# A change to a kernel

A Trainium2 kernel in raw Bass. Each change is traced through the code before it is run; then its result is given, and at the end why.

## The inputs

From the reference program:

~~~python
kernel_name = 'mk_conv_seq_d2_conv_nchw128_54ff0b'
~~~

The reference program's inputs, by name, type and shape:

~~~text
x: float32 [8, 128, 64, 64]
L0_conv_qkv_w: float32 [384, 128]
L0_conv_proj_w: float32 [128, 128]
L0_conv_attn_gn_g: float32 [128]
L0_conv_attn_gn_b: float32 [128]
L0_conv_he_dw_w: float32 [384, 1, 3, 3]
L0_conv_he_gn1_g: float32 [384]
L0_conv_he_gn1_b: float32 [384]
L0_conv_he_pw_w: float32 [384, 384]
L0_conv_he_gn2_g: float32 [384]
L0_conv_he_gn2_b: float32 [384]
L0_conv_alpha: float32 [1]
L0_conv_ffn_w1: float32 [256, 128]
L0_conv_ffn_gn1_g: float32 [256]
L0_conv_ffn_gn1_b: float32 [256]
L0_conv_ffn_w2: float32 [128, 256]
L0_conv_ffn_gn2_g: float32 [128]
L0_conv_ffn_gn2_b: float32 [128]
L1_conv_Wq: float32 [16, 128]
L1_conv_bq: float32 [16]
L1_conv_Wk: float32 [16, 128]
L1_conv_bk: float32 [16]
L1_conv_Wv: float32 [128, 128]
L1_conv_bv: float32 [128]
L1_conv_Wo: float32 [128, 128]
L1_conv_bo: float32 [128]
L1_conv_gamma: float32 [1]
~~~

## The kernel

This version passes the check below. Parts that the changes do not touch are left out, as marked.

~~~python
import concourse.bass as bass
from concourse import mybir
from contextlib import ExitStack
import numpy as np
B, C, H, W = 8, 128, 64, 64
N1 = H * W
HH = H // 2
N0 = HH * HH
NH, HD = 8, 16
KEEP = N0 // 2
NT = N0 // 128
PAIRS = NH // 2
R = 16
MT1 = N1 // 128
NCH = N1 // 512
TERMS = [(0, 0), (0, 1), (1, 0), (1, 1), (0, 2), (2, 0)]
KS = 16 * len(TERMS)
KA = KS + 3
COUNTS = 6
NA = 5
BISECT = 32
AIM = KEEP - 4
SLOPE = 6266.0
HALF = 0.02
V_AG, V_AB, V_H1G, V_H1B, V_H2G, V_H2B, V_F1G, V_F1B, V_F2G, V_F2B = 0, 1, 2, 5, 8, 11, 14, 16, 18, 19
V_BQK, V_BV, V_BO, V_ALPHA, V_GAMMA, NVEC = 20, 21, 22, 23, 24, 25
GN_CH = [4, 12, 12, 8, 4]
GN_BLK = [1, 3, 3, 2, 1]
GN_G = [V_AG, V_H1G, V_H2G, V_F1G, V_F2G]
GN_B = [V_AB, V_H1B, V_H2B, V_F1B, V_F2B]
GN_IND = [0, 1, 1, 4, 0]
class Chain:
    def __init__(self, eng, sem):
        self.eng, self.sem, self.n = eng, sem, 0
        eng.sem_clear(sem)
    def did(self, ins):
        self.n += 1
        ins.then_inc(self.sem, 1)
        return ins
    def wait(self):
        self.eng.wait_ge(self.sem, self.n)
    def link(self, ins):
        self.did(ins)
        self.wait()
def dwt_attention_kernel(nc, x, qkvT, projT, dw, pwT, w1T, w2T, qk1T, wv, woT, vec, cst, cstT, out,
                         images=B, taps=None):
    fp32, bf16, u32 = mybir.dt.float32, mybir.dt.bfloat16, mybir.dt.uint32
    ALU, ACT, AX = mybir.AluOpType, mybir.ActivationFunctionType, mybir.AxisListType
    ctx = ExitStack()
    with ctx:
        def sb(name, shape, dt=fp32):
            return ctx.enter_context(nc.sbuf_tensor(name, shape, dt))
        def sem(name):
            return ctx.enter_context(nc.semaphore(name))
        scr0 = nc.dram_tensor("scr0", [3, 2, 128, N0], bf16, kind="Internal").ap()
        scr1 = nc.dram_tensor("scr1", [3, 128, N0], bf16, kind="Internal").ap()
# ... lines 57 to 65 left out
        w_vo = sb("w_vo", [128, 128])
        vecs = sb("vecs", [128, NVEC])
        gbo = sb("gbo", [128, 1])
        cons = sb("cons", [128, 128 + 8 + 7 + 6 * 32])
        ident = cons[:, 0:128]
        headind = cons[:, 128:136]
        window = cons[:, 136:143]
        inds = cons[:, 143:].rearrange("p (k g) -> p k g", g=32)
        indT = sb("indT", [32, 6, 128])
        identb = sb("identb", [128, 128], bf16)
        mhalf = sb("mhalf", [128, 128])
        diag = sb("diag", [128, 27, 128])
        Xin = sb("Xin", [128, N1])
        X1 = sb("X1", [128, N1])
        arena = sb("arena", [128, 2 * NT, N0])
        QPKP = sb("QPKP", [128, 2, NH, N0], bf16)
        QP, KP = QPKP[:, 0], QPKP[:, 1]
        LL = sb("LL", [128, N0])
        PAD = sb("PAD", [128, 3, HH + 2, HH + 2])
        VT = sb("VT", [128, NT, NH, HD + 1])
        O = sb("O", [128, NT, NH, HD])
        JA = sb("JA", [128, 2, N0])
        JD = sb("JD", [128, 2, N0])
        SUM = sb("SUM", [128, 2, NT])
        CA = sb("CA", [128, 2, NT])
        CD = sb("CD", [128, 2, NT])
        TE = sb("TE", [128, 2, 2, NT])
        BR = sb("BR", [128, 2, 2, 2, NT])
        MK = sb("MK", [128, 2, 2, NT], u32)
        MK2 = sb("MK2", [128, 2, NT], u32)
        E2 = sb("E2", [128, 2, NT])
        DD = sb("DD", [128, 2, 2, NT])
        DR = sb("DR", [128, 2, NT])
        TN = sb("TN", [128, 2, NT])
        M8 = sb("M8", [128, 2, NT, 8])
        OH = sb("OH", [128, 2, NT, 7])
        PM = sb("PM", [128, 2, NT, 7])
        TS = sb("TS", [128, 2, NT])
        TR = sb("TR", [128, 2, NT])
        TP = sb("TP", [128, 2, 3, NT], bf16)
        TPT = sb("TPT", [24, 2, 128], bf16)
        FOUND = sb("FOUND", [128, 2, 1])
        FOUNDI = sb("FOUNDI", [1, 1], mybir.dt.int32)
        RO = sb("RO", [128, NT])
        SSM = sb("SSM", [128, 128])
        RN = sb("RN", [128, 128])
        BN = sb("BN", [128, 16, 6])
        MV = sb("MV", [128, 3, 2])
        ST = sb("ST", [128, 3, 2])
        GG = sb("GG", [32, 2])
        GV = sb("GV", [32, 2])
        SC = sb("SC", [128, 3])
        SH = sb("SH", [128, 3])
        SM = sb("SM", [128, 3])
        MX = sb("MX", [128, 4, NCH])
        MM = sb("MM", [128, 4])
        MR = sb("MR", [128, 4])
        MP = sb("MP", [128, 3, 4], bf16)
        MPT = sb("MPT", [12, 128], bf16)
        RD = sb("RD", [128, 4])
        JAb = JA[:, :, :].rearrange("p a n -> p (a n)").bitcast(bf16).rearrange("p (a n) -> p a n", n=N0)
        JDb = JD[:, :, :].rearrange("p a n -> p (a n)").bitcast(bf16).rearrange("p (a n) -> p a n", n=N0)
        flat = arena[:, :, :].rearrange("p a n -> p (a n)")
        DW = flat[:, 0:4 * N0].rearrange("p (k n) -> p k n", k=4)
        UU = flat[:, 4 * N0:8 * N0].rearrange("p (k n) -> p k n", k=4)
        SQ = flat[:, 8 * N0:10 * N0]
        QK = flat[:, 10 * N0:12 * N0]
        PT = flat[:, 12 * N0:15 * N0].bitcast(bf16).rearrange("p (a n) -> p a n", a=3)
        RE = flat[:, 0:2 * N0].rearrange("p (k c) -> p k c", c=128)
        OC = flat[:, 0:N0]
        Y = flat[:, N0:4 * N0].rearrange("p (k n) -> p k n", k=3)
        DL = flat[:, 4 * N0:8 * N0].rearrange("p (k n) -> p k n", k=4)
        IW = flat[:, 8 * N0:12 * N0].rearrange("p (k n) -> p k n", k=4)
        IX = flat[:, 12 * N0:16 * N0].rearrange("p (k n) -> p k n", k=4)
        HF = flat[:, 0:8 * N0].rearrange("p (o n) -> p o n", o=2)
        F2 = flat[:, 8 * N0:12 * N0]
        Q1 = flat[:, 12 * N0:13 * N0]
        PT1 = flat[:, 13 * N0:15 * N0].bitcast(bf16)[:, 0:3 * N0].rearrange("p (a n) -> p a n", a=3)
        V1 = flat[:, 0:MT1 * 129].rearrange("p (m c) -> p m c", c=129)
        P1 = flat[:, 5 * N0:7 * N0].rearrange("p (k n) -> p k n", n=512)
        ON = flat[:, 7 * N0:7 * N0 + 512].rearrange("p (i c) -> p i c", c=128)
        YO = flat[:, 8 * N0:9 * N0].rearrange("p (k n) -> p k n", n=512)
        QP1 = QPKP[:, 0].rearrange("p h n -> p (h n)")[:, 0:N1]
        KP1 = QPKP[:, 1].rearrange("p h n -> p (h n)")[:, 0:N1]
        PS = ctx.enter_context(nc.psum_tensor("PS", [128, 8, 512], fp32))
        def bank2(k):
            return PS[:, 2 * k:2 * k + 2, :].rearrange("p a n -> p (a n)")
        NWT = 13
        names = """w ws wvo cst xin dwt ll pad qk sq qkc ss ssm re rb qkn p0 r1 p1 p2 scrw qp v vt
          S eva evd t ca cd tp tt tpt qt st e p pv o apair dpair ot oc pj fnd fsum g1 g2 g3 g4 g5 dll cv y pw dl iw x1 xfree
          f1 hc ge f2 f2c f2n x2 q1 q1c p10 r11 p11 p12 scrw1 qp1 v1p v1c m mr mp mt mpt mq st1 e1 pv1 pvd on nt y1 out
          enda endd dset dimg dpr dch dgn pimg poolset""".split()
        s = {n: sem("s_" + n) for n in names}
        block = ctx.enter_context(nc.Block())
        @block.sync
        def _(sp):
            for dst, src in ((w_qkv, qkvT), (w_proj, projT), (w_dw, dw), (w_pw, pwT), (w_1, w1T), (w_2, w2T),
                             (w_qk1, qk1T), (w_v, wv), (w_oT, woT), (vecs, vec), (cons, cst), (indT, cstT)):
                sp.dma_start(dst[:], src).then_inc(s["w"], 16)
            with sp.Fori(0, images) as b:
                sp.wait_ge(s["xfree"], b + 1)
                sp.dma_start(Xin[:, :], x[bass.ds(b, 1)].rearrange("a c n -> c (a n)")).then_inc(s["xin"], 16)
                sp.wait_ge(s["p2"], b + 1)
                for a in range(3):
                    sp.dma_start(scr0[a].rearrange("q p n -> p q n"),
                                 PT[:, a, :].rearrange("p (q n) -> p q n", q=2)).then_inc(s["scrw"], 16)
                sp.wait_ge(s["scrw"], (b + 1) * 48)
                for j, (tq, tk) in enumerate(TERMS):
                    for w, (t, dst) in enumerate(((tq, QP), (tk, KP))):
                        sp.dma_start(dst[16 * j:16 * j + 16], scr0[t, w].rearrange("(h d) n -> d h n", d=HD))\
                            .then_inc(s["qp"], 16)
                with sp.Fori(0, PAIRS) as pr:
                    for hh in range(2):
                        sp.wait_ge(s["tpt"], (b * PAIRS + pr) * 2 + hh + 1)
                        for a in range(3):
                            sp.dma_start(QP[KS + a:KS + a + 1, bass.ds(pr * 2 + hh, 1), :].rearrange("p h (i n) -> p (h i) n", n=128),
                                         TPT[8 * a:8 * a + 8, hh, :]).then_inc(s["qt"], 16)
                sp.wait_ge(s["p12"], b + 1)
                for a in range(3):
                    sp.dma_start(scr1[a], PT1[:, a, :]).then_inc(s["scrw1"], 16)
                sp.wait_ge(s["scrw1"], (b + 1) * 48)
                for j, (tq, tk) in enumerate(TERMS):
                    for w, (t, dst) in enumerate(((tq, QP1), (tk, KP1))):
                        sp.dma_start(dst[16 * j:16 * j + 16].rearrange("p (j n) -> p j n", j=4),
                                     scr1[t].rearrange("(j s) n -> s j n", s=32)[16 * w:16 * w + 16]).then_inc(s["qp1"], 16)
                def max_rows(j, k):
                    sp.wait_ge(s["mpt"], k)
                    for a in range(3):
                        sp.dma_start(QP1[KS + a:KS + a + 1, bass.ds(j * 512, 512)].rearrange("p (i n) -> p i n", n=128),
                                     MPT[4 * a:4 * a + 4, :]).then_inc(s["mq"], 16)
                def store(j, k):
                    sp.wait_ge(s["y1"], k)
                    sp.dma_start(out[bass.ds(b, 1), :, bass.ds(j * 512, 512)].rearrange("a c n -> c (a n)"),
                                 YO[:, 0, :]).then_inc(s["out"], 16)
                max_rows(0, b * NCH + 1)
                with sp.Fori(0, NCH - 1) as j:
                    max_rows(j + 1, b * NCH + j + 2)
                    store(j, b * NCH + j + 1)
                store(NCH - 1, b * NCH + NCH)
            sp.wait_ge(s["out"], (images * NCH + 1) * 16)
        @block.tensor
        def _(pe):
            mm = nc.tensor.matmul
            def gn(b, g, n):
                pe.wait_ge(s["g1"], b * 5 + g + 1)
                for k in range(n):
                    last = mm(PS[0:32, 7, 0:2], inds[:, GN_IND[g] + k, :], ST[:, k, :], start=(k == 0), stop=(k == n - 1))
                last.then_inc(s["g2"], 1)
                pe.wait_ge(s["g4"], b * 5 + g + 1)
                for k in range(n):
                    last = mm(PS[:, 7, 8 + 2 * k:10 + 2 * k], indT[:, GN_IND[g] + k, :], GG[:, :], start=True, stop=True)
                last.then_inc(s["g5"], 1)
# ... lines 218 to 221 left out
            with pe.Fori(0, images) as b:
# ... lines 223 to 248 left out
                with pe.Fori(0, PAIRS) as pr:
                    P = b * PAIRS + pr
# ... lines 251 to 314 left out
                for k in range(16):
                    o, ch = divmod(k, 8)
                    if k >= 6:
                        pe.wait_ge(s["hc"], b * 16 + k - 5)
                    mm(PS[:, k % 6, :], w_1[:, 128 * o:128 * o + 128], X1[:, 512 * ch:512 * ch + 512],
                       start=True, stop=True).then_inc(s["f1"], 1)
                gn(b, 3, 2)
                for ch in range(8):
                    pe.wait_ge(s["ge"], b * 8 + 2 * (ch // 2) + 2)
                    if ch >= 6:
                        pe.wait_ge(s["f2c"], b * 8 + ch - 5)
                    for o in range(2):
                        last = mm(PS[:, ch % 6, :], w_2[:, o, :], HF[:, o, 512 * ch:512 * ch + 512], start=(o == 0), stop=(o == 1))
                    last.then_inc(s["f2"], 1)
                gn(b, 4, 1)
                pe.wait_ge(s["x2"], (b + 1) * 4)
                for j in range(4):
                    for h in range(2):
                        last = mm(PS[32 * j:32 * j + 32, h, :], w_qk1[:, :], X1[:, j * N0 + 512 * h:j * N0 + 512 * h + 512],
                                  start=True, stop=True, tile_position=(0, 32 * j))
                last.then_inc(s["q1"], 1)
                for k in range(8):
                    if k >= 4:
                        pe.wait_ge(s["v1c"], b * 8 + k - 3)
                    for m in range(4):
                        mt = 4 * k + m
                        last = mm(PS[:, 2 + k % 4, 128 * m:128 * m + 128], X1[:, 128 * mt:128 * mt + 128], w_vo[:, :],
                                  start=True, stop=True)
                    last.then_inc(s["v1p"], 1)
                pe.wait_ge(s["qp1"], (b + 1) * 192)
                pe.wait_ge(s["q1c"], b + 1)
                pe.wait_ge(s["v1c"], (b + 1) * 8)
                def maxima(j, k, base):
                    i, ch = divmod(k, NCH)
                    if k >= 3 or not isinstance(j, int):
                        pe.wait_ge(s["mr"], base + max(k - 2, 0))
                    mm(PS[:, k % 3, :], QP1[0:KS, bass.ds(j * 512 + 128 * i, 128)], KP1[0:KS, 512 * ch:512 * ch + 512],
                       start=True, stop=True).then_inc(s["m"], 1)
                def maxrow(k):
                    pe.wait_ge(s["mp"], k)
                    mm(PS[0:12, 3, 0:128], MP[:, :, :].rearrange("p a i -> p (a i)"), identb[:, :],
                       start=True, stop=True).then_inc(s["mt"], 1)
                def turn(k):
                    pe.wait_ge(s["on"], k)
                    for i in range(4):
                        last = mm(PS[:, 3, 128 * i:128 * i + 128], ON[:, i, :], ident, start=True, stop=True)
                    last.then_inc(s["nt"], 1)
                def chunk(j, more):
                    J = b * NCH + j
                    pe.wait_ge(s["mq"], (J + 1) * 48)
                    done = 0
                    for mt in range(MT1 + 1):
                        if mt < MT1:
                            if mt >= 2:
                                pe.wait_ge(s["e1"], J * MT1 + mt - 1)
                            mm(PS[:, 4 + mt % 2, :], KP1[0:KA, 128 * mt:128 * mt + 128], QP1[0:KA, bass.ds(j * 512, 512)],
                               start=True, stop=True).then_inc(s["st1"], 1)
                            if more:
                                while done < min(32, (mt + 1) * 4 // 3):
                                    maxima(j + 1, done, (J + 1) * 32)
                                    done += 1
                            if more and mt == 28:
                                maxrow(J + 2)
                        if mt >= 1:
                            m = mt - 1
                            pe.wait_ge(s["e1"], J * MT1 + m + 1)
                            if m == 0:
                                pe.wait_ge(s["on"], J + 1)
                            for i in range(4):
                                last = mm(PS[:, 6 + i // 2, 136 * (i % 2):136 * (i % 2) + 129], P1[:, m % 4, 128 * i:128 * i + 128],
                                          V1[:, m, :], start=(m == 0 and i % 2 == 0), stop=(m == MT1 - 1),
                                          skip_group_check=True)
                            last.then_inc(s["pv1"], 1)
                    if more:
                        pe.wait_ge(s["mpt"], J + 2)
                    turn(J + 2)
                for k in range(32):
                    maxima(0, k, b * NCH * 32)
                maxrow(b * NCH + 1)
                with pe.Fori(0, NCH - 1) as j:
                    chunk(j, True)
                chunk(NCH - 1, False)
        @block.scalar
        def _(act):
            A = nc.scalar.activation
            act.wait_ge(s["wvo"], 1)
            A(w_vo[:, :], PS[:, 0, 0:128], ACT.Copy).then_inc(s["ws"], 1)
            act.wait_ge(s["dset"], DSET)
            act.sem_inc(s["enda"], 1)
            act.sem_inc(s["apair"], 1)
            with act.Fori(0, images) as b:
                for k in range(4):
                    act.wait_ge(s["dwt"], b * 4 + k + 1)
                    if k == 0:
                        A(LL[:, :], UU[:, 0, :], ACT.Copy, scale=0.5).then_inc(s["ll"], 1)
                    else:
                        A(PAD[:, k - 1, 1:HH + 1, 1:HH + 1], UU[:, k, :].rearrange("p (y x) -> p y x", x=HH), ACT.Copy,
                          scale=0.5).then_inc(s["pad"], 1)
                act.wait_ge(s["qk"], b + 1)
                qk_ps = PS[:, 0:4, :].rearrange("p a n -> p (a n)")
                A(SQ, qk_ps, ACT.Square).then_inc(s["sq"], 1)
                A(QK, qk_ps, ACT.Copy).then_inc(s["qkc"], 1)
                act.wait_ge(s["v"], b + 1)
                for h in range(2):
                    last = A(VT[:, 4 * h:4 * h + 4, :, 0:HD], PS[:, h, :].rearrange("p (m h d) -> p m h d", h=NH, d=HD), ACT.Copy)
                last.then_inc(s["vt"], 1)
                act.wait_ge(s["qkn"], b + 1)
                A(PT[:, 0, :], QK, ACT.Copy).then_inc(s["p0"], 1)
                act.wait_ge(s["r1"], b + 1)
                A(PT[:, 1, :], QK, ACT.Copy).then_inc(s["p1"], 1)
                with act.Fori(0, PAIRS) as pr:
                    P = b * PAIRS + pr
# ... lines 427 to 440 left out
                    for hh in range(2):
                        act.wait_ge(s["tt"], P * 2 + hh + 1)
                        A(TPT[:, hh, :], PS[0:24, 7, 0:128], ACT.Copy).then_inc(s["tpt"], 1)
                        for mt in range(NT):
                            n = hh * NT + mt
                            act.wait_ge(s["st"], P * 2 * NT + n + 1)
                            if n >= 2:
                                act.wait_ge(s["p"], P * 2 * NT + n - 1)
                            A(JA[:, mt % 2, :], bank2(mt % 2), ACT.Exp, scale=0.25).then_inc(s["e"], 1)
                    act.wait_ge(s["e"], P * 2 * NT + 2 * NT)
                    act.sem_inc(s["apair"], 1)
                act.wait_ge(s["ot"], b + 1)
                A(OC, bank2(0), ACT.Copy).then_inc(s["oc"], 1)
                act.wait_ge(s["cst"], b * 5 + 2)
                for k in range(3):
                    A(Y[:, k, :], bank2(k), ACT.Silu, scale=SC[:, k:k + 1], bias=SH[:, k:k + 1]).then_inc(s["y"], 1)
                act.wait_ge(s["cst"], b * 5 + 3)
                for k in range(3):
                    A(DL[:, 1 + k, :], bank2(k), ACT.Identity, scale=SC[:, k:k + 1], bias=SH[:, k:k + 1]).then_inc(s["dl"], 1)
                for k in range(16):
                    o, ch = divmod(k, 8)
                    act.wait_ge(s["f1"], b * 16 + k + 1)
                    A(HF[:, o, 512 * ch:512 * ch + 512], PS[:, k % 6, :], ACT.Copy).then_inc(s["hc"], 1)
                act.wait_ge(s["cst"], b * 5 + 4)
                for q in range(4):
                    for o in range(2):
                        v = HF[:, o, N0 * q:N0 * q + N0]
                        A(v, v, ACT.Gelu, scale=SC[:, o:o + 1], bias=SH[:, o:o + 1]).then_inc(s["ge"], 1)
                for ch in range(8):
                    act.wait_ge(s["f2"], b * 8 + ch + 1)
                    A(F2[:, 512 * ch:512 * ch + 512], PS[:, ch % 6, :], ACT.Copy).then_inc(s["f2c"], 1)
                act.wait_ge(s["cst"], b * 5 + 5)
                for q in range(4):
                    v = F2[:, N0 * q:N0 * q + N0]
                    A(v, v, ACT.Identity, scale=SC[:, 0:1], bias=SH[:, 0:1]).then_inc(s["f2n"], 1)
                act.wait_ge(s["q1"], b + 1)
                A(Q1, bank2(0), ACT.Identity, bias=vecs[:, V_BQK:V_BQK + 1]).then_inc(s["q1c"], 1)
                act.wait_ge(s["q1c"], b + 1)
                A(PT1[:, 0, :], Q1, ACT.Copy).then_inc(s["p10"], 1)
                for k in range(8):
                    act.wait_ge(s["v1p"], b * 8 + k + 1)
                    A(V1[:, 4 * k:4 * k + 4, 0:128], PS[:, 2 + k % 4, :].rearrange("p (m c) -> p m c", c=128), ACT.Copy)\
                        .then_inc(s["v1c"], 1)
                    if k == 3:
                        act.wait_ge(s["r11"], b + 1)
                        A(PT1[:, 1, :], Q1, ACT.Copy).then_inc(s["p11"], 1)
                def maxrow(k):
                    act.wait_ge(s["mt"], k)
                    A(MPT[:, :], PS[0:12, 3, 0:128], ACT.Copy).then_inc(s["mpt"], 1)
                def chunk(j, more):
                    J = b * NCH + j
                    for mt in range(MT1):
                        act.wait_ge(s["st1"], J * MT1 + mt + 1)
                        act.wait_ge(s["pv1"], J * MT1 + mt + 1)
                        A(P1[:, mt % 4, :], PS[:, 4 + mt % 2, :], ACT.Exp, scale=0.25).then_inc(s["e1"], 1)
                        if more and mt == 28:
                            maxrow(J + 2)
                maxrow(b * NCH + 1)
                with act.Fori(0, NCH - 1) as j:
                    chunk(j, True)
                chunk(NCH - 1, False)
                act.wait_ge(s["e1"], (b + 1) * NCH * MT1)
                act.sem_inc(s["enda"], 1)
        @block.vector
        def _(dve):
            V = nc.vector
            def stats_to_channels(ch, g, b, n):
# ... lines 508 to 514 left out
                ch.link(V.tensor_tensor(GV[:, 0:1], GG[:, 1:2], GV[:, 0:1], ALU.subtract))
                V.tensor_scalar(GV[:, 0:1], GV[:, 0:1], 0.0, 1e-6, ALU.max, ALU.add).then_inc(s["g3"], 1)
                dve.wait_ge(s["g5"], b * 5 + g + 1)
                bc = PS[:, 7, 8:8 + 2 * n].rearrange("p (k t) -> p k t", t=2)
                ch.link(V.tensor_tensor(SC[:, 0:n], bc[:, :, 1], vecs[:, GN_G[g]:GN_G[g] + n], ALU.mult))
                ch.link(V.tensor_tensor(SM[:, 0:n], bc[:, :, 0], SC[:, 0:n], ALU.mult))
                V.tensor_tensor(SH[:, 0:n], vecs[:, GN_B[g]:GN_B[g] + n], SM[:, 0:n],
                                ALU.subtract).then_inc(s["cst"], 1)
                dve.wait_ge(s["cst"], b * 5 + g + 1)
            ch = Chain(dve, s["dset"])
            ch.did(V.memset(VT[:, :, :, HD:HD + 1], 1.0))
            ch.did(V.memset(QPKP[KS:KA, 1], 1.0))
            ch.did(V.memset(PAD[:, :, :, :], 0.0))
            ch.did(V.memset(mhalf[:, :], -0.5))
            dve.sem_inc(s["xfree"], 1)
            dve.sem_inc(s["endd"], 1)
            dve.sem_inc(s["dpair"], 1)
            dve.sem_inc(s["on"], 1)
            dve.sem_inc(s["pv1"], 4)
            dve.sem_inc(s["out"], 16)
            dve.wait_ge(s["w"], 16 * 12)
            ch.did(V.tensor_copy(identb[:, :], ident))
            for t in range(27):
                ch.did(V.tensor_scalar(diag[:, t, :], ident, w_dw[:, t:t + 1], None, ALU.mult))
            for c, n in ((V_AG, 2), (V_F2G, 2), (V_H2G, 6)):
                ch.did(V.tensor_scalar(vecs[:, c:c + n], vecs[:, c:c + n], 0.1, None, ALU.mult))
            ch.wait()
            ch.did(V.tensor_scalar(vecs[:, V_H2G:V_H2G + 6], vecs[:, V_H2G:V_H2G + 6], vecs[:, V_ALPHA:V_ALPHA + 1], None, ALU.mult))
            dve.wait_ge(s["ws"], 1)
            ch.link(V.tensor_tensor(gbo[:, :], PS[:, 1, 0:1], vecs[:, V_BO:V_BO + 1], ALU.add))
            ch.link(V.tensor_tensor(gbo[:, :], gbo[:, :], vecs[:, V_GAMMA:V_GAMMA + 1], ALU.mult))
            assert ch.n == DSET, ch.n
            with dve.Fori(0, images) as b:
                ch = Chain(dve, s["dimg"])
                dve.wait_ge(s["ss"], b + 1)
                V.tensor_scalar(SSM[:, :], PS[:, 4, 0:128], 1e-24, None, ALU.max).then_inc(s["ssm"], 1)
                dve.wait_ge(s["rb"], b + 1)
                dve.wait_ge(s["qkc"], b + 1)
                V.tensor_tensor(QK, QK, PS[:, 4:8, :].rearrange("p a n -> p (a n)"), ALU.mult).then_inc(s["qkn"], 1)
                dve.wait_ge(s["p0"], b + 1)
                V.tensor_tensor(QK, QK, PT[:, 0, :], ALU.subtract).then_inc(s["r1"], 1)
                dve.wait_ge(s["p1"], b + 1)
                V.tensor_tensor(PT[:, 2, :], QK, PT[:, 1, :], ALU.subtract).then_inc(s["p2"], 1)
                with dve.Fori(0, PAIRS) as pr:
                    P = b * PAIRS + pr
# ... lines 560 to 572 left out
                    def count(hh, k):
                        for i in range(NA, NT):
                            m = (2 * k + hh) * (NT - NA) + i - NA
                            if m >= 4:
                                dve.wait_ge(s["cd"], P * 2 * COUNTS * (NT - NA) + m - 3)
                            V.tensor_scalar(JDb[:, m % 4, :], arena[:, hh * NT + i, :], TE[:, hh, 0, i:i + 1], None,
                                            ALU.is_ge, ALU.add, accum_out=CD[:, hh, i:i + 1]).then_inc(s["cd"], 1)
                    def excess(hh, k):
                        dve.wait_ge(s["ca"], (P * 2 * COUNTS + 2 * k + hh + 1) * NA)
                        dve.wait_ge(s["cd"], (P * 2 * COUNTS + 2 * k + hh + 1) * (NT - NA))
                        cp.did(V.tensor_scalar(TE[:, hh, 1, 0:NA], CA[:, hh, 0:NA], -0.5, float(KEEP - AIM), ALU.mult, ALU.add))
                        cp.link(V.tensor_scalar(TE[:, hh, 1, NA:NT], CD[:, hh, NA:NT], float(-AIM), None, ALU.add))
# ... lines 585 to 610 left out
                    def top8(hh, i):
                        z = JD[:, i % 2, :]
                        cp.link(V.scalar_tensor_tensor(z, arena[:, hh * NT + i, :], TE[:, hh, 0, i:i + 1],
                                                       arena[:, hh * NT + i, :], ALU.is_ge, ALU.subtract, reverse1=True))
                        cp.did(V.max(M8[:, hh, i, :], z))
# ... lines 616 to 662 left out
                    def mask(hh, mt):
                        n = hh * NT + mt
                        dve.wait_ge(s["e"], P * 2 * NT + n + 1)
                        V.scalar_tensor_tensor(arena[:, n, :], bank2(mt % 2), 0.0, JA[:, mt % 2, :], ALU.is_ge, ALU.mult)\
                            .then_inc(s["p"], 1)
                    def heads_out(hh):
                        dve.wait_ge(s["pv"], P * 2 + hh + 1)
                        sums = PS[:, 6, 0:17 * NT].rearrange("p (i d) -> p i d", d=17)
                        cp.link(V.reciprocal(RO[:, :], sums[:, :, 16]))
                        V.tensor_tensor(O[:, :, bass.ds(pr * 2 + hh, 1), :].rearrange("p i h d -> p i (h d)"), sums[:, :, 0:16],
                                        RO[:, :].unsqueeze(2).to_broadcast([128, NT, 16]), ALU.mult).then_inc(s["o"], 1)
# ... lines 674 to 695 left out
                stats_to_channels(ch, 0, b, 1)
                V.tensor_scalar(DL[:, 0, :], bank2(1), SC[:, 0:1], SH[:, 0:1], ALU.mult, ALU.add).then_inc(s["dll"], 1)
                dve.wait_ge(s["dll"], b + 1)
                for g, src in ((1, "cv"), (2, "pw")):
# ... lines 700 to 716 left out
                for k in range(16):
                    o, c8 = divmod(k, 8)
                    dve.wait_ge(s["hc"], b * 16 + k + 1)
                    ch.did(V.bn_stats(BN[:, k, :], HF[:, o, 512 * c8:512 * c8 + 512]))
                ch.wait()
# ... lines 722 to 724 left out
                for k in range(8):
                    dve.wait_ge(s["f2c"], b * 8 + k + 1)
                    ch.did(V.bn_stats(BN[:, k, :], F2[:, 512 * k:512 * k + 512]))
                ch.wait()
                ch.did(V.bn_aggr(MV[:, 0, :], BN[:, 0:8, :].rearrange("p a s -> p (a s)")))
                stats_to_channels(ch, 4, b, 1)
                for q in range(4):
                    dve.wait_ge(s["f2n"], b * 4 + q + 1)
                    v = X1[:, N0 * q:N0 * q + N0]
                    V.tensor_tensor(v, v, F2[:, N0 * q:N0 * q + N0], ALU.add).then_inc(s["x2"], 1)
                ch.did(V.memset(V1[:, :, 128:129], 1.0))
                dve.wait_ge(s["p10"], b + 1)
                V.tensor_tensor(Q1, Q1, PT1[:, 0, :], ALU.subtract).then_inc(s["r11"], 1)
                dve.wait_ge(s["p11"], b + 1)
                V.tensor_tensor(PT1[:, 2, :], Q1, PT1[:, 1, :], ALU.subtract).then_inc(s["p12"], 1)
                ch.wait()
                def maxima(k, base):
                    i, c8 = divmod(k, NCH)
                    dve.wait_ge(s["m"], base + k + 1)
                    V.reduce_max(MX[:, i, c8:c8 + 1], PS[:, k % 3, :], AX.X).then_inc(s["mr"], 1)
                def parts(cc, base):
                    dve.wait_ge(s["mr"], base + 32)
                    cc.link(V.tensor_reduce(MM[:, :], MX[:, :, :], AX.X, ALU.max))
                    cc.link(V.tensor_scalar(MP[:, 0, :], MM[:, :], -1.0, None, ALU.mult))
                    cc.link(V.scalar_tensor_tensor(MR[:, :], MM[:, :], -1.0, MP[:, 0, :], ALU.mult, ALU.subtract))
                    cc.link(V.tensor_copy(MP[:, 1, :], MR[:, :]))
                    V.tensor_tensor(MP[:, 2, :], MR[:, :], MP[:, 1, :], ALU.subtract).then_inc(s["mp"], 1)
                def chunk(j, more):
                    J = b * NCH + j
                    cc = Chain(dve, s["dch"])
                    if more:
                        for k in range(32):
                            maxima(k, (J + 1) * 32)
                        parts(cc, (J + 1) * 32)
                    dve.wait_ge(s["pv1"], (J + 1) * MT1 + 4)
                    sums = PS[:, 6:8, 0:272].rearrange("p k (i c) -> p k i c", c=136)
                    rd = RD[:, :].rearrange("p (k i) -> p k i", i=2)
                    cc.link(V.reciprocal(rd, sums[:, :, :, 128]))
                    cc.link(V.tensor_scalar(RD[:, :], RD[:, :], vecs[:, V_GAMMA:V_GAMMA + 1], None, ALU.mult))
                    for i in range(4):
                        last = V.tensor_scalar(ON[:, i, :], sums[:, i // 2, i % 2, 0:128], RD[:, i:i + 1], None, ALU.mult)
                    last.then_inc(s["on"], 1)
                    dve.wait_ge(s["nt"], J + 1)
                    dve.wait_ge(s["out"], (J + 1) * 16)
                    V.scalar_tensor_tensor(YO[:, 0, :], PS[:, 3, :], gbo[:, 0:1], X1[:, bass.ds(j * 512, 512)],
                                           ALU.add, ALU.add).then_inc(s["y1"], 1)
                c0 = Chain(dve, s["dch"])
                for k in range(32):
                    maxima(k, b * NCH * 32)
                parts(c0, b * NCH * 32)
                with dve.Fori(0, NCH - 1) as j:
                    chunk(j, True)
                chunk(NCH - 1, False)
                dve.wait_ge(s["y1"], (b + 1) * NCH)
                dve.sem_inc(s["endd"], 1)
        @block.gpsimd
        def _(pool):
            G = nc.gpsimd
            TT = G.tensor_tensor
            pool.wait_ge(s["dset"], DSET)
            def power(b, g):
                pool.wait_ge(s["g3"], b * 5 + g + 1)
                TT(GG[:, 1:2], GV[:, 0:1], mhalf[0:32, 0:1], ALU.pow).then_inc(s["g4"], 1)
            with pool.Fori(0, images) as b:
                pool.sem_clear(s["pimg"])
                pool.wait_ge(s["xin"], (b + 1) * 16)
                pool.wait_ge(s["endd"], b + 1)
                pool.wait_ge(s["enda"], b + 1)
                v = Xin[:, :].rearrange("p (y a x c) -> p y a x c", a=2, x=HH, c=2)
                x1, x2, x3, x4 = v[:, :, 0, :, 0], v[:, :, 1, :, 0], v[:, :, 0, :, 1], v[:, :, 1, :, 1]
                d = [DW[:, k, :].rearrange("p (y x) -> p y x", x=HH) for k in range(4)]
                TT(d[0], x1, x2, ALU.add).then_inc(s["pimg"], 1)
                TT(d[1], x3, x4, ALU.add).then_inc(s["pimg"], 1)
                TT(d[2], x2, x1, ALU.subtract).then_inc(s["pimg"], 1)
                TT(d[3], x4, x3, ALU.subtract).then_inc(s["pimg"], 1)
                pool.wait_ge(s["pimg"], 4)
                for k, (p, q, op) in enumerate(((0, 1, ALU.add), (1, 0, ALU.subtract), (2, 3, ALU.add), (3, 2, ALU.subtract))):
                    TT(UU[:, k, :], DW[:, p, :], DW[:, q, :], op).then_inc(s["dwt"], 1)
                pool.wait_ge(s["dwt"], (b + 1) * 4)
                pool.wait_ge(s["ssm"], b + 1)
                TT(RN[:, :], SSM[:, :], mhalf[:, :], ALU.pow).then_inc(s["pimg"], 1)
                pool.wait_ge(s["pimg"], 5)
                G.tensor_copy(RE.rearrange("p k (h d) -> p (k h) d", d=HD),
                              RN[:, :].unsqueeze(2).to_broadcast([128, 128, HD])).then_inc(s["re"], 1)
                power(b, 0)
                power(b, 1)
                power(b, 2)
                pool.wait_ge(s["dll"], b + 1)
                pool.wait_ge(s["dl"], (b + 1) * 3)
                for k, (p, q, op) in enumerate(((0, 1, ALU.subtract), (0, 1, ALU.add), (2, 3, ALU.subtract), (2, 3, ALU.add))):
                    TT(IW[:, k, :], DL[:, p, :], DL[:, q, :], op).then_inc(s["pimg"], 1)
                pool.wait_ge(s["pimg"], 9)
                for k, (p, q, op) in enumerate(((0, 2, ALU.subtract), (0, 2, ALU.add), (1, 3, ALU.subtract), (1, 3, ALU.add))):
                    TT(IX[:, k, :], IW[:, p, :], IW[:, q, :], op).then_inc(s["iw"], 1)
                power(b, 3)
                power(b, 4)
DSET = 38
_SHAPE = (B, C, H, W)
def laid_out(inputs):
    f = {k: np.asarray(v) for k, v in inputs.items()}
    L0 = {k[8:]: v for k, v in f.items() if k.startswith("L0_conv_")}
    L1 = {k[8:]: v for k, v in f.items() if k.startswith("L1_conv_")}
    c = np.ascontiguousarray
    def cols(v):
        return v.reshape(-1, 128).T
    bqk = np.tile(np.concatenate([L1["bq"], L1["bk"]]), 4).reshape(128, 1)
    vec = np.concatenate([
        cols(L0["attn_gn_g"]), cols(L0["attn_gn_b"]), cols(L0["he_gn1_g"]), cols(L0["he_gn1_b"]),
        cols(L0["he_gn2_g"]), cols(L0["he_gn2_b"]), cols(L0["ffn_gn1_g"]), cols(L0["ffn_gn1_b"]),
        cols(L0["ffn_gn2_g"]), cols(L0["ffn_gn2_b"]), bqk, cols(L1["bv"]), cols(L1["bo"]),
        np.broadcast_to(L0["alpha"].reshape(1, 1), (128, 1)), np.broadcast_to(L1["gamma"].reshape(1, 1), (128, 1))], axis=1)
    p = np.arange(128)
    ind = np.zeros((128, 6, 32), np.float32)
    for k, (blk, per) in enumerate(((0, 4), (0, 12), (1, 12), (2, 12), (0, 8), (1, 8))):
        ind[p, k, (blk * 128 + p) // per] = 1
    head = np.zeros((128, 8), np.float32)
    head[p, p // HD] = 1
    win = np.broadcast_to(3 - np.arange(7, dtype=np.float32) - 0.25, (128, 7))
    cst = np.concatenate([np.eye(128, dtype=np.float32), head, win, ind.reshape(128, -1)], axis=1)
    return {
        "x": c(f["x"].reshape(B, C, N1)), "qkvT": c(L0["qkv_w"].T), "projT": c(L0["proj_w"].T),
        "dw": c(L0["he_dw_w"].reshape(3, 128, 9).transpose(1, 0, 2).reshape(128, 27)),
        "pwT": c(L0["he_pw_w"].T.reshape(3, 128, 384).transpose(1, 0, 2)), "w1T": c(L0["ffn_w1"].T),
        "w2T": c(L0["ffn_w2"].T.reshape(2, 128, 128).transpose(1, 0, 2)),
        "qk1T": c(np.concatenate([L1["Wq"], L1["Wk"]]).T), "wv": c(L1["Wv"]), "woT": c(L1["Wo"].T),
        "vec": c(vec), "cst": c(cst), "cstT": c(ind.transpose(2, 1, 0)),
    }
def kernel(**inputs):
    import concourse.bacc as _bacc
    from concourse.bass_utils import run_bass_kernel_spmd as _run
    nc = _bacc.Bacc("TRN2", target_bir_lowering=False, num_devices=1)
    arrays = laid_out(inputs)
    args = [nc.dram_tensor(f"in_{k}", a.shape, mybir.dt.float32, kind="ExternalInput").ap() for k, a in arrays.items()]
    out = nc.dram_tensor("out_0", (B, C, N1), mybir.dt.float32, kind="ExternalOutput").ap()
    dwt_attention_kernel(nc, *args, out)
    r = _run(nc, [{f"in_{k}": a for k, a in arrays.items()}], core_ids=[0])
    return r.results[0]["out_0"].reshape(_SHAPE)
~~~

## The check

Each version is built for the chip and then run in the instruction-level simulator with its race detector on. The run must end, and the outputs must be finite and agree with the reference within bounds. A version can fail by a data race, a semaphore race, a deadlock, NaN or inf, wrong values, a read of memory that it has not written, or a refusal by the build. The simulator fills memory that was never written with NaN and refuses most reads of bytes that still belong to an earlier tile.

## Change 1, to the kernel above

~~~diff
--- before.py
+++ after.py
@@ -74,6 +74,7 @@
         indT = sb("indT", [32, 6, 128])
         identb = sb("identb", [128, 128], bf16)
         mhalf = sb("mhalf", [128, 128])
+        ones = sb("ones", [128, 128])
         diag = sb("diag", [128, 27, 128])
         Xin = sb("Xin", [128, N1])
         X1 = sb("X1", [128, N1])
@@ -122,7 +123,6 @@
         MR = sb("MR", [128, 4])
         MP = sb("MP", [128, 3, 4], bf16)
         MPT = sb("MPT", [12, 128], bf16)
-        RD = sb("RD", [128, 4])
         JAb = JA[:, :, :].rearrange("p a n -> p (a n)").bitcast(bf16).rearrange("p (a n) -> p a n", n=N0)
         JDb = JD[:, :, :].rearrange("p a n -> p (a n)").bitcast(bf16).rearrange("p (a n) -> p a n", n=N0)
         flat = arena[:, :, :].rearrange("p a n -> p (a n)")
@@ -141,9 +141,10 @@
         F2 = flat[:, 8 * N0:12 * N0]
         Q1 = flat[:, 12 * N0:13 * N0]
         PT1 = flat[:, 13 * N0:15 * N0].bitcast(bf16)[:, 0:3 * N0].rearrange("p (a n) -> p a n", a=3)
-        V1 = flat[:, 0:MT1 * 129].rearrange("p (m c) -> p m c", c=129)
-        P1 = flat[:, 5 * N0:7 * N0].rearrange("p (k n) -> p k n", n=512)
-        ON = flat[:, 7 * N0:7 * N0 + 512].rearrange("p (i c) -> p i c", c=128)
+        V1 = flat[:, 0:MT1 * 128].rearrange("p (m c) -> p m c", c=128)
+        P1 = flat[:, 4 * N0:8 * N0].rearrange("p (k n) -> p k n", n=512)
+        DN = flat[:, 9 * N0:10 * N0].rearrange("p (k n) -> p k n", n=512)
+        UN = flat[:, 10 * N0:11 * N0].rearrange("p (k n) -> p k n", n=512)
         YO = flat[:, 8 * N0:9 * N0].rearrange("p (k n) -> p k n", n=512)
         QP1 = QPKP[:, 0].rearrange("p h n -> p (h n)")[:, 0:N1]
         KP1 = QPKP[:, 1].rearrange("p h n -> p (h n)")[:, 0:N1]
@@ -153,7 +154,7 @@
         NWT = 13
         names = """w ws wvo cst xin dwt ll pad qk sq qkc ss ssm re rb qkn p0 r1 p1 p2 scrw qp v vt
           S eva evd t ca cd tp tt tpt qt st e p pv o apair dpair ot oc pj fnd fsum g1 g2 g3 g4 g5 dll cv y pw dl iw x1 xfree
-          f1 hc ge f2 f2c f2n x2 q1 q1c p10 r11 p11 p12 scrw1 qp1 v1p v1c m mr mp mt mpt mq st1 e1 pv1 pvd on nt y1 out
+          f1 hc ge f2 f2c f2n x2 q1 q1c p10 r11 p11 p12 scrw1 qp1 v1p v1c m mr mp mt mpt mq st1 e1 pv1 da db dn un y1 out
           enda endd dset dimg dpr dch dgn pimg poolset""".split()
         s = {n: sem("s_" + n) for n in names}
         block = ctx.enter_context(nc.Block())
@@ -346,7 +347,7 @@
                 pe.wait_ge(s["v1c"], (b + 1) * 8)
                 def maxima(j, k, base):
                     i, ch = divmod(k, NCH)
-                    if k >= 3 or not isinstance(j, int):
+                    if k >= 3 or not isinstance(j, int) or j > 0:
                         pe.wait_ge(s["mr"], base + max(k - 2, 0))
                     mm(PS[:, k % 3, :], QP1[0:KS, bass.ds(j * 512 + 128 * i, 128)], KP1[0:KS, 512 * ch:512 * ch + 512],
                        start=True, stop=True).then_inc(s["m"], 1)
@@ -354,12 +355,13 @@
                     pe.wait_ge(s["mp"], k)
                     mm(PS[0:12, 3, 0:128], MP[:, :, :].rearrange("p a i -> p (a i)"), identb[:, :],
                        start=True, stop=True).then_inc(s["mt"], 1)
-                def turn(k):
-                    pe.wait_ge(s["on"], k)
-                    for i in range(4):
-                        last = mm(PS[:, 3, 128 * i:128 * i + 128], ON[:, i, :], ident, start=True, stop=True)
-                    last.then_inc(s["nt"], 1)
-                def chunk(j, more):
+                def totals(J):
+                    pe.wait_ge(s["da"], (J + 1) * 24 + 6)
+                    pe.wait_ge(s["db"], (J + 1) * 8 + 2)
+                    for k in range(2):
+                        last = mm(PS[:, 7, :], ones[:, :], DN[:, k, :], start=(k == 0), stop=(k == 1))
+                    last.then_inc(s["dn"], 1)
+                def chunk(j, first, more):
                     J = b * NCH + j
                     pe.wait_ge(s["mq"], (J + 1) * 48)
                     done = 0
@@ -369,6 +371,8 @@
                                 pe.wait_ge(s["e1"], J * MT1 + mt - 1)
                             mm(PS[:, 4 + mt % 2, :], KP1[0:KA, 128 * mt:128 * mt + 128], QP1[0:KA, bass.ds(j * 512, 512)],
                                start=True, stop=True).then_inc(s["st1"], 1)
+                            if mt == 1 and not first:
+                                totals(J - 1)
                             if more:
                                 while done < min(32, (mt + 1) * 4 // 3):
                                     maxima(j + 1, done, (J + 1) * 32)
@@ -379,26 +383,21 @@
                             m = mt - 1
                             pe.wait_ge(s["e1"], J * MT1 + m + 1)
                             if m == 0:
-                                pe.wait_ge(s["on"], J + 1)
-                            for i in range(4):
-                                last = mm(PS[:, 6 + i // 2, 136 * (i % 2):136 * (i % 2) + 129], P1[:, m % 4, 128 * i:128 * i + 128],
-                                          V1[:, m, :], start=(m == 0 and i % 2 == 0), stop=(m == MT1 - 1),
-                                          skip_group_check=True)
-                            last.then_inc(s["pv1"], 1)
-                    if more:
-                        pe.wait_ge(s["mpt"], J + 2)
-                    turn(J + 2)
+                                pe.wait_ge(s["un"], J + 1)
+                            mm(PS[:, 6, :], V1[:, m, :], P1[:, m % 8, :], start=(m == 0), stop=(m == MT1 - 1)).then_inc(s["pv1"], 1)
                 for k in range(32):
                     maxima(0, k, b * NCH * 32)
                 maxrow(b * NCH + 1)
-                with pe.Fori(0, NCH - 1) as j:
-                    chunk(j, True)
-                chunk(NCH - 1, False)
+                chunk(0, True, True)
+                with pe.Fori(1, NCH - 1) as j:
+                    chunk(j, False, True)
+                chunk(NCH - 1, False, False)
+                totals(b * NCH + NCH - 1)
         @block.scalar
         def _(act):
             A = nc.scalar.activation
             act.wait_ge(s["wvo"], 1)
-            A(w_vo[:, :], PS[:, 0, 0:128], ACT.Copy).then_inc(s["ws"], 1)
+            A(w_vo[:, :], PS[:, 0, 0:128], ACT.Identity, scale=vecs[:, V_GAMMA:V_GAMMA + 1]).then_inc(s["ws"], 1)
             act.wait_ge(s["dset"], DSET)
             act.sem_inc(s["enda"], 1)
             act.sem_inc(s["apair"], 1)
@@ -492,7 +491,11 @@
                     for mt in range(MT1):
                         act.wait_ge(s["st1"], J * MT1 + mt + 1)
                         act.wait_ge(s["pv1"], J * MT1 + mt + 1)
-                        A(P1[:, mt % 4, :], PS[:, 4 + mt % 2, :], ACT.Exp, scale=0.25).then_inc(s["e1"], 1)
+                        if mt % 4 == 3:
+                            act.wait_ge(s["db"], J * 8 + mt // 4 + 1)
+                        else:
+                            act.wait_ge(s["da"], J * 24 + mt // 4 * 3 + mt % 4 + 1)
+                        A(P1[:, mt % 8, :], PS[:, 4 + mt % 2, :], ACT.Exp, scale=0.25).then_inc(s["e1"], 1)
                         if more and mt == 28:
                             maxrow(J + 2)
                 maxrow(b * NCH + 1)
@@ -526,11 +529,15 @@
             ch.did(V.memset(QPKP[KS:KA, 1], 1.0))
             ch.did(V.memset(PAD[:, :, :, :], 0.0))
             ch.did(V.memset(mhalf[:, :], -0.5))
+            ch.did(V.memset(ones[:, :], 1.0))
             dve.sem_inc(s["xfree"], 1)
             dve.sem_inc(s["endd"], 1)
             dve.sem_inc(s["dpair"], 1)
-            dve.sem_inc(s["on"], 1)
-            dve.sem_inc(s["pv1"], 4)
+            dve.sem_inc(s["un"], 1)
+            dve.sem_inc(s["dn"], 1)
+            dve.sem_inc(s["pv1"], 8)
+            dve.sem_inc(s["da"], 6)
+            dve.sem_inc(s["db"], 2)
             dve.sem_inc(s["out"], 16)
             dve.wait_ge(s["w"], 16 * 12)
             ch.did(V.tensor_copy(identb[:, :], ident))
@@ -732,7 +739,6 @@
                     dve.wait_ge(s["f2n"], b * 4 + q + 1)
                     v = X1[:, N0 * q:N0 * q + N0]
                     V.tensor_tensor(v, v, F2[:, N0 * q:N0 * q + N0], ALU.add).then_inc(s["x2"], 1)
-                ch.did(V.memset(V1[:, :, 128:129], 1.0))
                 dve.wait_ge(s["p10"], b + 1)
                 V.tensor_tensor(Q1, Q1, PT1[:, 0, :], ALU.subtract).then_inc(s["r11"], 1)
                 dve.wait_ge(s["p11"], b + 1)
@@ -749,32 +755,52 @@
                     cc.link(V.scalar_tensor_tensor(MR[:, :], MM[:, :], -1.0, MP[:, 0, :], ALU.mult, ALU.subtract))
                     cc.link(V.tensor_copy(MP[:, 1, :], MR[:, :]))
                     V.tensor_tensor(MP[:, 2, :], MR[:, :], MP[:, 1, :], ALU.subtract).then_inc(s["mp"], 1)
-                def chunk(j, more):
+                def add_den(J, m):
+                    dve.wait_ge(s["e1"], J * MT1 + m + 1)
+                    if m == 7:
+                        dve.wait_ge(s["dn"], J + 1)
+                        V.tensor_tensor(DN[:, 1, :], P1[:, 3, :], P1[:, 7, :], ALU.add).then_inc(s["db"], 2)
+                    elif m > 7:
+                        dve.wait_ge(s["db"], J * 8 + m // 4 + 2)
+                        V.tensor_tensor(DN[:, 1, :], DN[:, 1, :], P1[:, m % 8, :], ALU.add).then_inc(s["db"], 1)
+                def lift(J):
+                    dve.wait_ge(s["pv1"], (J + 1) * MT1 + 8)
+                    V.tensor_copy(UN[:, 0, :], PS[:, 6, :]).then_inc(s["un"], 1)
+                def finish(cc, j):
+                    J = b * NCH + j
+                    dve.wait_ge(s["dn"], J + 2)
+                    cc.link(V.reciprocal(UN[:, 1, :], PS[:, 7, :]))
+                    dve.wait_ge(s["un"], J + 2)
+                    cc.link(V.tensor_tensor(UN[:, 1, :], UN[:, 0, :], UN[:, 1, :], ALU.mult))
+                    dve.wait_ge(s["out"], (J + 1) * 16)
+                    V.scalar_tensor_tensor(YO[:, 0, :], UN[:, 1, :], gbo[:, 0:1],
+                                           X1[:, bass.ds(j * 512, 512)], ALU.add, ALU.add).then_inc(s["y1"], 1)
+                def chunk(j, first, more):
                     J = b * NCH + j
                     cc = Chain(dve, s["dch"])
+                    if not first:
+                        lift(J - 1)
+                    for k in range(32):
+                        if more:
+                            maxima(k, (J + 1) * 32)
+                        if k == 1 and not first:
+                            finish(cc, j - 1)
+                        if k >= 4 and k % 4 == 0:
+                            add_den(J, k - 1)
                     if more:
-                        for k in range(32):
-                            maxima(k, (J + 1) * 32)
                         parts(cc, (J + 1) * 32)
-                    dve.wait_ge(s["pv1"], (J + 1) * MT1 + 4)
-                    sums = PS[:, 6:8, 0:272].rearrange("p k (i c) -> p k i c", c=136)
-                    rd = RD[:, :].rearrange("p (k i) -> p k i", i=2)
-                    cc.link(V.reciprocal(rd, sums[:, :, :, 128]))
-                    cc.link(V.tensor_scalar(RD[:, :], RD[:, :], vecs[:, V_GAMMA:V_GAMMA + 1], None, ALU.mult))
-                    for i in range(4):
-                        last = V.tensor_scalar(ON[:, i, :], sums[:, i // 2, i % 2, 0:128], RD[:, i:i + 1], None, ALU.mult)
-                    last.then_inc(s["on"], 1)
-                    dve.wait_ge(s["nt"], J + 1)
-                    dve.wait_ge(s["out"], (J + 1) * 16)
-                    V.scalar_tensor_tensor(YO[:, 0, :], PS[:, 3, :], gbo[:, 0:1], X1[:, bass.ds(j * 512, 512)],
-                                           ALU.add, ALU.add).then_inc(s["y1"], 1)
+                    add_den(J, 31)
                 c0 = Chain(dve, s["dch"])
                 for k in range(32):
                     maxima(k, b * NCH * 32)
                 parts(c0, b * NCH * 32)
-                with dve.Fori(0, NCH - 1) as j:
-                    chunk(j, True)
-                chunk(NCH - 1, False)
+                chunk(0, True, True)
+                with dve.Fori(1, NCH - 1) as j:
+                    chunk(j, False, True)
+                chunk(NCH - 1, False, False)
+                lift(b * NCH + NCH - 1)
+                c1 = Chain(dve, s["dch"])
+                finish(c1, NCH - 1)
                 dve.wait_ge(s["y1"], (b + 1) * NCH)
                 dve.sem_inc(s["endd"], 1)
         @block.gpsimd
@@ -818,7 +844,21 @@
                     TT(IX[:, k, :], IW[:, p, :], IW[:, q, :], op).then_inc(s["iw"], 1)
                 power(b, 3)
                 power(b, 4)
-DSET = 38
+                with pool.Fori(0, NCH) as j:
+                    J = b * NCH + j
+                    n = 0
+                    for m in range(MT1):
+                        if m % 4 == 3:
+                            continue
+                        pool.wait_ge(s["e1"], J * MT1 + m + 1)
+                        if m == 1:
+                            pool.wait_ge(s["dn"], J + 1)
+                            TT(DN[:, 0, :], P1[:, 0, :], P1[:, 1, :], ALU.add).then_inc(s["da"], 2)
+                        elif m > 1:
+                            pool.wait_ge(s["da"], J * 24 + n + 6)
+                            TT(DN[:, 0, :], DN[:, 0, :], P1[:, m % 8, :], ALU.add).then_inc(s["da"], 1)
+                        n += 1
+DSET = 39
 _SHAPE = (B, C, H, W)
 def laid_out(inputs):
     f = {k: np.asarray(v) for k, v in inputs.items()}
~~~

### Trace

1. The hunks, in order.
   - A `ones` tile [128,128] is added and `RD` is removed.
   - `V1` becomes 32 x 128 words. `P1` becomes 8 slots at 4*N0..8*N0, `DN` sits at 9*N0 and `UN` at 10*N0, each of 2 x 512.
   - Semaphores `pvd on nt` give way to `da db dn un`.
   - PE `maxima` waits also for int j > 0. `turn` becomes `totals` (bank 7), PV becomes one matmul into bank 6, and chunk 0 is peeled.
   - ACT scales `w_vo` by gamma and adds `da`/`db` waits with P1 slot `mt % 8`.
   - DVE setup adds a memset and initial increments, and the ones-column memset of V1 goes.
   - DVE `chunk` gains `lift`, `finish` and `add_den`, interleaved with `maxima`.
   - Pool gains a loop adding into `DN[:, 0]`. `DSET` becomes 39.

2. Space. `ones` adds 512 B per partition and `RD` frees 16 B. The printed tiles, with the unseen weights sized from their host arrays, come to roughly 208,750 B against 212,992 B (the Trainium skill's SBUF page gives 224 less 16 KiB). That is within 5 KiB, but an exact sum is impossible with the allocation lines left out; it appears to fit.

3. Arena layout. V1 ends at word 4096 = 4*N0, P1 covers 4096..8191, YO 8192..9215, DN 9216..10239 and UN 10240..11263. Q1 starts at 12288. F2 (8*N0..12*N0) is under YO, DN and UN. Pool's first DN write waits on `e1`, which follows `st1`, which follows PE's wait on `x2` = 4 per image, so F2's last reads are complete.

4. Setup. DVE counts 5 memsets + 1 copy + 27 diag + 3 + 1 + 2 = 39 = `DSET`. Initial values are un 1, dn 1, pv1 8, da 6, db 2. Gamma has moved into w_vo, and gbo still holds (.. + bo) * gamma. Algebraically, UN * 1/sum + gbo + X1 matches the old result.

5. Is `da` consistent? At J = 0, m=1 raises it 6 to 8. m=2 (n=2) waits 8 and leaves 9. m=30 (n=23) waits 29 and leaves 30, which is what `totals(0)` needs. ACT at mt=8 waits 7, met only by the jump to 8, after P1[0] and P1[1] are read. mt=12 waits 10, set by m=4. For J=1, mt=0 waits 25, set by m=24. All slots match.

6. Is `db` consistent? m=7 raises it 2 to 4, m=11 to 5, m=31 to 10. ACT at mt=11 waits 3 (P1[3] read at m=7), at mt=19 waits 5 (m=11), at mt=31 waits 8 (m=23). `totals(0)` waits 10. These agree.

7. P1 against PV: pv1 starts at 8, and ACT at mt waits J*32+mt+1, exactly PV of mt-8. For bank 6, PE waits `un` J+1, given by `lift(J-1)`. For bank 7, `totals(J)` waits `db`, whose chunk-J increments follow `finish(J-1)` and its linked reciprocal on DVE. `DN` reuse is held by `dn`. Bank access is ordered.

8. The removed waits: `on` is replaced by `un`, `nt` by `dn`, while PE's `mpt` wait guarded bank 3 for `turn`, which no longer exists. Bank 3 is now written by `maxrow` alone. The next one waits `mp`, and that chain passes through mq, st1 and `m` after the earlier `mpt`. This closes.

9. Does the new DVE interleaving admit a cycle with PE? DVE in chunk J issues, for each k, `maxima(k, (J+1) * 32)`, and then at k = 4, 8, ... `add_den(J, k - 1)`, whose first line is `dve.wait_ge(s["e1"], J * MT1 + m + 1)`. Previously DVE's maxima never waited on `e1`. PE runs ahead on maxima: `while done < min(32, (mt + 1) * 4 // 3)`, each with `pe.wait_ge(s["mr"], base + max(k - 2, 0))`. Let base = (J+1)*32.

10. First trips, J=0, base 32.
    - At DVE k=4, mr = base+5 and `e1` 4 is awaited. PE must reach ST(3), past mt=2, where 3*4//3 = 4 maxima are issued. The last, k=3, needs mr base+1. Passes.
    - At k=8, mr = base+9 and `e1` 8 is awaited. ST(7) comes after mt=6, with 28//3 = 9 maxima. k=8 needs base+6. Passes.
    - At k=12, ST(11) comes after mt=10, with 44//3 = 14 maxima. k=13 needs base+11, and DVE has base+13. Passes.
    - At k=16, ST(15) comes after mt=14, with 20 maxima. k=19 needs base+17, and DVE has exactly base+17. Passes with nothing spare.

11. k=20. DVE has finished `maxima(20)`, so mr = base+21. It then enters `add_den(0, 19)` and waits `e1` >= 20.
    - The 20th `e1` is ACT's mt=19, which waits `st1` >= 20.
    - PE issues ST(19) only after the whole mt=18 body. After mt=17, done = 18*4//3 = 24. At mt=18 the bound is 19*4//3 = 76//3 = 25, so `maxima(1, 24, 32)` is issued.
    - It waits mr >= base + 22. DVE has supplied only 21, and the 22nd is `maxima(21)`, placed after the blocked wait.

12. Can another producer break this? `mr` is incremented only in DVE's `maxima`, `st1` only by PE's ST matmul, and `e1` only by ACT. ACT has no spare count: it has completed mt=18 at most, giving `e1` = 19. The PE wait stands before ST(19) in PE's own program, and PE's reorder window concerns weight loads, not a sequencer wait. So PE waits for DVE, DVE for ACT, and ACT for PE.

13. Is the branch reached before any other stop? `chunk(0, True, True)` has more=True on all three engines, `lift` and `finish` are skipped by first=True, and earlier `add_den` waits are met as in step 10. Pool needs `e1`, `dn` (initially 1, enough for chunk 0) and its own `da`, and supplies ACT through m=18. Nothing depends on timing, since these are fixed counts.

14. Remaining places. `finish(cc, j-1)` at k=1 needs `dn` from `totals(J-1)` at PE mt=1, which is issued before `maxima` 1, so it does not block. The last chunk has no maxima and would run. Neither matters, since chunk 0 of image 0 stops first.

15. Weighing: buffers, banks and slot counts hold, and the build finds plausible space and legal operands. The fault is the three-way wait at DVE k=20, certain on every schedule in the first chunk of image 0. No wrong value would reach the output before it. The forecast is a hang.

Verdict before the run: it deadlocks (chance of passing: 3 in 100).

### Result

The version deadlocked.

~~~text
DeadlockException: Deadlock detected!
simulate(): machine quiescent with 13 timeline(s) still parked — deadlock:
  Core 0: PE waits for DVE, DVE waits for ACT, ACT waits for PE.
  The program has branches, so an instruction said to be still to come may never run.
  Core 0: PE is stuck at I-1492 (Matmult, kernel.py:352): s_mr (Sem177) is 53 and must be >= 54. DVE I-4560 (TensorReduce, kernel.py:750) adds 1 on each pass of its loop, and DVE is stuck in that loop at I-4800; 95 more instructions would add to it.
  Core 0: DVE is stuck at I-4800 (RegisterAlu, just before kernel.py:765): s_e1 (Sem183) is 19 and must be >= 20. ACT I-2791 (Activation, kernel.py:498) adds 1 on each pass of its loop, and ACT is stuck in that loop at I-2941; 63 more instructions would add to it.
  Core 0: ACT is stuck at I-2941 (EventSemaphore, just before kernel.py:498): s_st1 (Sem182) is 19 and must be >= 20. PE I-1326 (Matmult, kernel.py:372) adds 1 on each pass of its loop, and PE is stuck in that loop at I-1492; 95 more instructions would add to it.
  Core 0: SP is stuck at I-5471 (FusedRegOps, just before kernel.py:195): s_mpt (Sem180) is 1 and must be >= 2. ACT I-2772 (Activation, kernel.py:488) adds 1 on each pass of its loop, and ACT is stuck in that loop at I-2941; 1 more instruction would add to it.
  Core 0: PL is st
~~~

## Trying a fix

Step 11 of the trace found this. `s_mr` 53 of 54 is its base 32 plus 21 of 22, at `maxima(1, 24, 32)`; `s_e1` and `s_st1` at 19 of 20 are the waits for `add_den(0, 19)` and exp 19. `add_den(0, 23)` at k=24 repeats the slip: 57 of 59.

~~~diff
--- before.py
+++ after.py
@@ -786,6 +786,6 @@
                         if k == 1 and not first:
                             finish(cc, j - 1)
-                        if k >= 4 and k % 4 == 0:
-                            add_den(J, k - 1)
+                        if k >= 7 and k % 4 == 3:
+                            add_den(J, k - 4)
                     if more:
                         parts(cc, (J + 1) * 32)
~~~

`add_den(J, m)` now follows m+5 maxima: 24 against 22 needed at m=19, 28 against 27 at m=23, 32 against 29 at m=27. The opposite risk is lateness: exp 11 needs m=7, now before `maxima(17)`; exp 19 needs m=11, before `maxima(28)`. `parts` still follows m=27, which needs no `maxrow`. Counts and space are unchanged. Later chunks, `finish` and the next image have not run yet, so a hidden fault is the remaining risk. Chance of passing: 86 in 100.

The patched version passed the check.

The run confirms the forecast: chunk 0, later chunks, `finish` and the next image all end with accepted values; the patched version was not run on a chip. The patch cures the ring by placing each `add_den` in the loop behind three more maxima, and adds no wait. It gives up only early release: slots 3 and 7 of `P1` are freed three maxima later in chunks with maxima.

## Why change 1 failed

The rule is that a consumer may wait for a result that comes through a producer only after releasing every item that the producer's program asks of it ahead of that result. Here `(mt + 1) * 4 // 3` sets how far PE's maxima run ahead, and `max(k - 2, 0)` sets what each of them asks of DVE.

In the kernel before the change, DVE's maxima had no `e1` wait between them. A chip would hang too: the counts are fixed, and the Trainium skill's page on debugging hangs names an unsatisfiable set of semaphore waits as a cause (not run).

The trace in hindsight. The forecast was right. Step 11 decided it, with DVE having "supplied only 21", and step 12 correctly closed the ring through ACT.

Step 8 is false where it says "Bank 3 is now written by `maxrow` alone": `PS[:, 2 + k % 4, ...]` and `PS[:, k % 6, :]` write it too, earlier in each image. Step 13 is inexact where it gives `chunk(0, True, True)` to all three engines: ACT's loop calls `chunk(j, True)`, so `more` is true there as well and the forecast stands.

Step 2 rested on left-out allocation lines. The program was built and simulated, so the space doubt is settled. The recounted `da`, `db` and `pv1` schedules of steps 5 to 7 agree with the code, and the patched version, which keeps their counts, passed.

To carry over. When a wait is inserted into a consumer's loop, compare, at each inserted place, how many items the consumer has released with how many the producer's program requires before it issues what is awaited. Check every trip, since here the margin was enough at k=16 and one short at k=20.
